# A change to a kernel

A Trainium2 kernel in raw Bass. Each change is traced through the code before it is run; then its result is given, and at the end why.

## The inputs

From the reference program:

~~~python
kernel_name = 'mk_xattn_ffn_d2_seqx_r4_843b65'
~~~

The reference program's inputs, by name, type and shape:

~~~text
x: float32 [2, 512, 256]
ctx_1024: float32 [2, 1024, 256]
fside_Bx16xSxS2_0: float32 [2, 16, 512, 1024]
fside_SxS2_0: float32 [512, 1024]
mask_1x1xSxS2_bk1: bool [1, 1, 512, 1024]
mask_BxS2_bf0: bool [2, 1024]
L0_xattn_Wq: float32 [256, 256]
L0_xattn_bq: float32 [256]
L0_xattn_Wk: float32 [256, 256]
L0_xattn_bk: float32 [256]
L0_xattn_Wv: float32 [256, 256]
L0_xattn_bv: float32 [256]
L0_xattn_Wo: float32 [256, 256]
L0_xattn_bo: float32 [256]
L0_ffn_router_w: float32 [256, 8]
L0_ffn_w0_kernel: float32 [8, 256, 1368]
L0_ffn_w1_kernel: float32 [8, 256, 1368]
L0_ffn_wo_kernel: float32 [8, 1368, 256]
L1_xattn_Wq: float32 [256, 256]
L1_xattn_bq: float32 [256]
L1_xattn_Wk: float32 [256, 256]
L1_xattn_bk: float32 [256]
L1_xattn_Wv: float32 [256, 256]
L1_xattn_bv: float32 [256]
L1_xattn_Wo: float32 [256, 256]
L1_xattn_bo: float32 [256]
L1_ffn_conf_w: float32 [8, 256]
L1_ffn_conf_b: float32 [8]
L1_ffn_gate_w: float32 [8, 1024, 256]
L1_ffn_up_w: float32 [8, 1024, 256]
L1_ffn_down_w: float32 [8, 256, 1024]
L1_ffn_wealth: float32 [8]
~~~

## The kernel

This version passes the check below. Parts that the changes do not touch are left out, as marked.

~~~python
from contextlib import ExitStack, contextmanager
import concourse.bass as bass
from concourse import mybir
F32 = mybir.dt.float32
BF16 = mybir.dt.bfloat16
U8 = mybir.dt.uint8
U32 = mybir.dt.uint32
I32 = mybir.dt.int32
ALU = mybir.AluOpType
ACT = mybir.ActivationFunctionType
AX = mybir.AxisListType
P = 128
B, SQ, SK, D = 2, 512, 1024, 256
NH, DH = 16, 16
TOK = B * SQ
NT = TOK // P
DT = D // P
QT = SQ // P
KT = SK // P
HG = 4
NG = NH // HG
E0, H0, CAP = 8, 1368, 32
# ... lines 23 to 30 left out
STACK = 6 * DH
N_DMA = 6
PADROW = STACK
# ... lines 34 to 39 stand in the diff
    def __init__(self, nc, t):
        self.nc, self.t, self.sems = nc, t, []
    def sem(self, name):
        s = self.nc.alloc_semaphore(name=name)
        self.sems.append(s)
        return s
    @contextmanager
    def stage(self):
# ... lines 48 to 52 left out
            self.nc.all_engine_barrier()
# ... lines 54 to 59 stand in the diff
    nc = pr.nc
    nc.gpsimd.memset(pr.ident[:], 0.0).then_inc(zero, 1)
# ... lines 62 to 77 left out
class RowPass:
    def __init__(self, pr, c, l, m, tag):
        self.pr, self.l, self.m = pr, l, m
        self.junk = pr.sb(c, f"junk{tag}", [P, 2, 512], F32)
        self.ps = pr.banks(c, f"s_ps{tag}", 2)
        self.ready, self.done = pr.sem(f"s_ready{tag}"), pr.sem(f"mx_done{tag}")
        self.step = pr.sem(f"row_step{tag}")
    def scores(self, pe, jobs):
        for u, j in jobs:
            i, b = divmod(u, B)
            h, half, qt = j // 8, j % 8 // 4, j % 4
            pe.wait_ge(self.done, u * 32 + j + 1)
            pe.matmul(self.ps[:, j % 2], stack(self.pr.Q[b], MROW, i % 2, h, slice(qt * P, (qt + 1) * P)),
                      stack(self.pr.K[b], MROW, i % 2, h, slice(half * 512, (half + 1) * 512)),
                      start=True, stop=True).then_inc(self.ready, 1)
# ... lines 93 to 107 left out
def row_plan(before):
    after = [(u, j) for u in range(1, NU) for j in range(32)]
    plan = {(-1, 0): after[:before]}
    at = before
    for u in range(NU):
        for kt in range(KT):
            n = 32 * u + 4 * (kt + 1) + AHEAD
            if u == 0:
                n = before + -(-(32 + AHEAD - before) * (kt + 1) // KT)
            plan[u, kt] = after[at:n]
            at = max(at, n)
    return plan
# ... lines 120 to 124 left out
        self.pr, self.l, self.m, self.first = pr, l, m, first
        self.junk = pr.sb(c, f"junk{l}", [P, self.BANKS, 512], F32)
        self.ps = pr.banks(c, f"s_ps{l}", self.BANKS)
        self.ready, self.done = pr.sem(f"s_ready{l}"), pr.sem(f"mx_done{l}")
# ... lines 129 to 151 left out
    def scores(self, pe, jobs):
        for u, j in jobs:
            i, b = divmod(u, B)
            h, half, qt = j // 8, j % 8 // 4, j % 4
            self.free(pe, "job", u, j)
            pe.matmul(self.ps[:, self.bank("job", u, j)],
                      stack(self.pr.Q[b], MROW, i % 2, h, slice(qt * P, (qt + 1) * P)),
                      stack(self.pr.K[b], MROW, i % 2, h, slice(half * 512, (half + 1) * 512)),
                      start=True, stop=True).then_inc(self.ready, 1)
# ... lines 161 to 178 left out
    def cut(self, pool, u, b, c2):
        k = (u - self.first) * 2 + c2
        pool.wait_ge(self.done, u * 32 + 16 * (c2 + 1))
        if k >= 2:
            pool.wait_ge(self.row_done, k - 1)
        split_max(self.pr, pool, self.m, b, c2, k, self.chain, self.cut_done)
    def turn(self, pe, u, c2):
        pe.wait_ge(self.cut_done, (u - self.first) * 2 + c2 + 1)
        self.free(pe, "turn", u, c2)
        out = self.ps[:, self.bank("turn", u, c2)].bitcast(BF16)
        for q in range(2 * QT):
            mm = pe.transpose(out[STACK:ROWS, q * P:(q + 1) * P], self.m.mpart[:, c2, q], self.pr.ident_bf[:])
        mm.then_inc(self.turned, 1)
# ... lines 192 to 213 left out
class FirstMax:
    def __init__(self, pr, c, m):
        self.pr, self.m = pr, m
# ... lines 217 to 222 left out
    def cut(self, pool, row, c2):
        pool.wait_ge(row.done, 2 + 16 * (c2 + 1))
        split_max(self.pr, pool, self.m, 0, c2, c2, self.chain, self.cut_done)
    def turn(self, pe, c2):
        pe.wait_ge(self.cut_done, c2 + 1)
        if c2:
            pe.wait_ge(self.row_done, 1)
        for q in range(2 * QT):
            mm = pe.transpose(self.ps[STACK:ROWS, q * P:(q + 1) * P], self.m.mpart[:, c2, q], self.pr.ident_bf[:])
        mm.then_inc(self.turned, 1)
    def write(self, act, c2):
        act.wait_ge(self.turned, c2 + 1)
        self.pr.nc.scalar.activation(self.pr.Q[0][STACK:ROWS, 0, 2 * c2:2 * c2 + 2].rearrange("p h q -> p (h q)"),
                                     self.ps[STACK:ROWS, :], ACT.Copy).then_inc(self.row_done, 1)
def opening(pr, m):
# ... lines 238 to 248 stand in the diff
        mcol = pr.sb(c, "mask_cols", [P, KT, SQ // 4], U32)
        k_parts = pr.sb(c, "k_parts", [P, 3, DT, B * SK], BF16)
# ... lines 251 to 257 stand in the diff
        var, root, rstd = (pr.sb(c, f"an0_{x}", [P, NT], F32) for x in ("var", "root", "rstd"))
        kq_ps = pr.banks(c, "kq_ps", 3)
        v_ps = pr.banks(c, "v_ps", 2)
# ... lines 261 to 269 stand in the diff
        s_rstd, s_y, s_tr, s_yT = (pr.sem(f"an0_{x}") for x in ("rstd_done", "y", "tr", "yT"))
# ... lines 271 to 294 stand in the diff
                def tokens(i):
# ... lines 296 to 303 left out
                for b in range(B):
                    sp.dma_start(pr.K[b][STACK:ROWS].rearrange("p s h k -> p (s h) k"),
                                 const[:].unsqueeze(1).broadcast_to([4, 2 * HG, SK])).then_inc(const_in, 16)
                    sp.dma_start(pr.Q[b][PADROW:PADROW + 1].rearrange("p s h q -> p (s h) q"),
# ... lines 308 to 357 stand in the diff
                g = nc.gpsimd
# ... lines 359 to 368 left out
                def low(n):
# ... lines 370 to 372 left out
                    g.tensor_tensor(part(n, 2), rest[:, n % 3], part(n, 1), ALU.subtract).then_inc(lo_done, 1)
                for n in range(NA):
                    low(n)
                g.iota(pr.desc[:], pattern=[[-1, 8]], base=8, channel_multiplier=0,
# ... lines 377 to 384 stand in the diff
                    pool.wait_ge(lo_done, n - 2)
# ... lines 386 to 403 stand in the diff
                                pe.wait_ge(s_yT, 2 * (ch + 1))
                            if 3 <= n < NA + 3:
                                pe.wait_ge(rest_done, n - 2)
                            elif n >= NA + 3:
                                pe.wait_ge(full_done, n - 2 - NA)
                                pe.wait_ge(hi_done, n - 2)
# ... lines 410 to 413 left out
                def turn(half):
                    for j in range(2):
                        pe.wait_ge(s_y, 4 * half + 2 * j + 2)
                        if half:
                            pe.wait_ge(s_yT, j + 1)
                        for i in range(2):
                            for k in range(DT):
                                mm = pe.transpose(v_ps[:, j, (k * 2 + i) * P:(k * 2 + i + 1) * P],
                                                  pr.y[:, 4 * half + 2 * j + i, k * P:(k + 1) * P], pr.ident[:])
                        mm.then_inc(s_tr, 1)
# ... lines 424 to 431 stand in the diff
                    mm.then_inc(v_ready, 1)
# ... lines 433 to 438 left out
                cell(2)
                turn(1)
# ... lines 441 to 471 stand in the diff
                                  t["ctxT"][:, cols].rearrange("(t p) n -> p t n", p=P)).then_inc(ctx_in[i], 16)
# ... lines 473 to 476 left out
                def turned_out(j):
                    act.wait_ge(s_tr, j + 1)
# ... lines 479 to 491 stand in the diff
                        act.wait_ge(drest_done, n - NA - 1)
                    a.activation(full[:, n % 2], kq_ps[:, n % 3], ACT.Identity, bias=bias(n)).then_inc(full_done, 1)
                def middle(n):
                    if n < NA:
                        act.wait_ge(rest_done, n + 1)
# ... lines 497 to 504 stand in the diff
                turned_out(1)
# ... lines 506 to 515 left out
                high(4)
# ... lines 517 to 534 stand in the diff
                v = nc.vector
# ... lines 536 to 557 left out
                def normalise(half):
                    dve.wait_ge(s_rstd, 5 * half + 5)
                    for i in range(half * NT // 2, (half + 1) * NT // 2):
                        v.tensor_scalar(pr.y[:, i], pr.x[:, i], mv[:, i, 0:1], rstd[:, i:i + 1],
                                        ALU.subtract, ALU.mult).then_inc(s_y, 1)
                def remainder(n):
                    dve.wait_ge(hi_done, n + 1)
                    if n >= 3:
                        dve.wait_ge(lo_done, n - 2)
                    v.scalar_tensor_tensor(out=rest[:, n % 3], in0=kq_ps[:, n % 3], scalar=bias(n), in1=part(n, 0),
# ... lines 568 to 580 stand in the diff
                normalise(1)
                dve.wait_ge(wq_done, 1)
                for n in range(2, NA):
                    remainder(n)
# ... lines 585 to 596 stand in the diff
        self.mv = pr.sb(c, f"{tag}_mv", [P, NT, 2], F32)
# ... lines 598 to 604 left out
        nc, pr = self.pr.nc, self.pr
# ... lines 606 to 624 left out
    def tensor(self, pe, ps, use=None):
# ... lines 626 to 638 left out
    def scalar(self, act, ps, between=None):
        act.wait_ge(self.s_var, 1)
        self.pr.nc.scalar.activation(self.root[:], self.var[:], ACT.Sqrt).then_inc(self.s_root, 1)
        if between:
            between()
        for j in range(NT // 2):
            act.wait_ge(self.s_tr, j + 1)
            self.pr.nc.scalar.activation(self.pr.yT[:, :, 2 * j * P:2 * (j + 1) * P],
                                         ps[:, j % 2].rearrange("p (k n) -> p k n", k=DT),
                                         ACT.Copy).then_inc(self.s_yT, 1)
def by_head(w):
    return w.rearrange("p k (g h d) -> p (k g) h d", h=HG, d=DH)
def by_inner(w):
    return w.rearrange("p k (g d h) -> p (k g) h d", h=HG, d=DH)
def bias_in(eng, dst, src, done):
    for i in range(2):
        at = slice(i * HG * DH, (i + 1) * HG * DH)
        eng.dma_start(dst[at], src[at].rearrange("(h d) t -> d h t", h=HG)).then_inc(done, 16)
# ... lines 657 to 660 left out
def k_stack(pr, sp, l, i, b):
    src = scratch(pr, "k_scr", l, i, b, SK).rearrange("d p h k -> d p (h k)")
    for r, n, part in K_ROWS:
        sp.dma_start(pr.K[b][r * DH:(r + n) * DH, bass.ds(i % 2, 1)].rearrange("r o h k -> r (o h k)"),
                     src[:, part:part + 1].broadcast_to([DH, n, HG * SK])).then_inc(pr.load[l][b], 16)
def q_stack(pr, sp, l, i, b):
    src = scratch(pr, "q_scr", l, i, b, SQ).rearrange("d p h k -> d p (h k)")
# ... lines 668 to 678 stand in the diff
    for p in range(3):
        sp.dma_start(dst[:, p], m.q_parts[at:at + HG * DH, p, i // 2, b * SQ:(b + 1) * SQ]).then_inc(m.q_out[i][b], 16)
class Queries:
    CH = TOK // 512
    NQ = DT * CH
    def __init__(self, pr, c, m, prob, tps, qps):
        self.pr, self.m, self.tps, self.qps = pr, m, tps, qps
        self.norm = NormSteps(pr, c, "an1")
        self.bq = pr.sb(c, "bq1", [P, DT], F32)
        self.bq4 = pr.sb(c, "bq41", [P, DT], F32)
        flat = prob[:].rearrange("p i h q -> p (i h q)")
        self.wq_raw, self.wq = (flat[:, i * 512:(i + 1) * 512].rearrange("p (t n) -> p t n", t=DT) for i in range(2))
        self.full, self.rest = (flat[:, i * 1024:(i + 1) * 1024].rearrange("p (i n) -> p i n", i=2) for i in (1, 2))
# ... lines 692 to 694 left out
        self.b4, self.ready, self.full_done, self.hi_done = (pr.sem(f"{x}1") for x in ("bq4_", "q_ready", "q_full_", "q_hi"))
        self.rest_done, self.mid_done, self.lo_done, self.s_pad = (
            pr.sem(f"{x}1") for x in ("q_rest_", "q_mid", "q_lo", "s_pad"))
    def part(self, n, p):
        dt, ch = divmod(n, self.CH)
# ... lines 700 to 707 left out
        pr, m, t = self.pr, self.m, self.pr.t
# ... lines 709 to 745 left out
        def middle(n):
            act.wait_ge(self.rest_done, n + 1)
            a.activation(self.part(n, 1), self.rest[:, n % 2], ACT.Copy).then_inc(self.mid_done, 1)
# ... lines 749 to 767 left out
    def vector(self, dve):
        v = self.pr.nc.vector
        def low(n):
# ... lines 771 to 785 left out
def attend(pr, l, m):
    nc, t = pr.nc, pr.t
    with pr.stage() as c:
# ... lines 789 to 795 stand in the diff
        x_bias = pr.sem(f"x_bias{l}")
        st_ready, exp_done, pv_done = (pr.sem(f"{x}{l}") for x in ("st_ready", "exp_done", "pv_done"))
        pool_step, sp_step = (pr.sem(f"{x}_step{l}") for x in ("pool", "sp"))
        evac_done, v_copied = (pr.sem(f"{x}{l}") for x in ("evac_done", "v_copied"))
        v_ready, v_read, v_sum = (pr.sem(f"{x}{l}") for x in ("v1_ready", "v1_read", "v1_sum"))
# ... lines 801 to 806 left out
        with nc.Block() as block:
            @block.sync
            def _(sp):
# ... lines 810 to 824 left out
                for u in range(2 * B, NU):
                    sp.wait_ge(st_ready, (u - 3) * 16)
# ... lines 827 to 832 stand in the diff
                    sp.wait_ge(cut_out, 48)
            @block.gpsimd
            def _(pool):
# ... lines 836 to 861 left out
                if l == 1:
# ... lines 863 to 875 left out
                    row.cut(pool, 0, 0, 1)
# ... lines 877 to 882 stand in the diff
# ... lines 883 to 888 left out
# ... lines 889 to 894 stand in the diff
# ... lines 895 to 920 left out
                def value(n):
                    if n >= 4:
                        pe.wait_ge(v_read, n - 3)
                    else:
                        pe.wait_ge(ask.hi_done, n + 1)
                    for k in range(DT):
                        mm = pe.matmul(st_ps[:, n % 4, 0:D], m.ctx[:, k, n * P:(n + 1) * P], m.wv[:, k],
                                       start=(k == 0), stop=(k == DT - 1))
                    mm.then_inc(v_ready, 1)
# ... lines 930 to 1020 left out
            def _(dve):
                if l == 0:
                    dve.sem_inc(row.done, 32 + len(plan[-1, 0]))
                else:
                    ask.vector(dve)
                    dve.wait_ge(m.rows_in, 16)
                    row.maxima(dve, [(0, j) for j in range(32)])
                for u in range(NU):
                    for kt in range(KT):
                        row.maxima(dve, plan[u, kt])
# ... lines 1031 to 1076 left out
        def _(act):
            for i in range(NT):
                act.wait_ge(t_ready, i + 1)
                if i >= 2:
                    act.wait_ge(y_ready, i - 1)
                nc.scalar.activation(oT[:, i % 2], t_ps[:, i % 2, 0:D].rearrange("p (k n) -> p k n", k=DT),
                                     ACT.Copy).then_inc(t_done, 1)
# ... lines 1084 to 1111 left out
def attention_memory(pr, c, l):
    m = Mem()
    m.vals = pr.sb(c, f"vals_all{l}", [P, B * KT, D], F32)
# ... lines 1115 to 1119 left out
    m.q_out = [[pr.sem(f"q_out{l}{i}{b}") for b in range(B)] for i in range(NG)]
    if l == 0:
        m.bias_hi = pr.sb(c, "bias_hi", [P, KT, SQ], BF16)
    else:
        m.bias3 = pr.sb(c, "bias3", [3 * 32, 4, KT, SQ], BF16)
# ... lines 1125 to 1134 stand in the diff
    with pr.stage() as c:
# ... lines 1136 to 1145 left out
def moe_capacity(pr):
# ... lines 1147 to 1152 stand in the diff
        w2 = [pr.sb(c, f"w2_{s}", [P, NJ, D], F32) for s in range(2)]
# ... lines 1154 to 1162 left out
        with pr.stage() as c1:
            norm = NormSteps(pr, c1, "fn0")
# ... lines 1165 to 1167 left out
            raw, tmp, only, rest = g3("raw"), g3("gate_tmp"), g3("gate_only"), g3("gate_rest")
            first, second, amount = g3("first"), g3("second"), [g3("amount0"), g3("amount1")]
            top, low, gate, where = g2("top"), g2("low"), [g2("gate0"), g2("gate1")], g2("where")
            spot = [pr.sb(c1, f"spot{k}", [P, NT, CAP], F32) for k in range(2)]
            comb = pr.sb(c1, "comb", [P, NT, E0, CAP], F32)
# ... lines 1173 to 1182 stand in the diff
                @block.sync
                def _(sp):
                    sp.dma_start(rw[:], t["router"].rearrange("(t p) e -> p t e", p=P)).then_inc(r_in, 16)
                    load_weights(sp, 0, 0)
                    load_weights(sp, 1, 1)
                @block.gpsimd
                def _(pool):
                    norm.pool(pool)
                @block.tensor
                def _(pe):
                    def logits(j):
                        pe.wait_ge(r_in, 16)
                        pe.wait_ge(norm.s_yT, j + 1)
                        for g in (2 * j, 2 * j + 1):
                            for k in range(DT):
# ... lines 1198 to 1218 stand in the diff
                        if j >= 2:
                            pe.wait_ge(ct_done, j - 1)
                        for i in range(2):
                            for h in range(2):
                                mm = pe.transpose(tps[:, j % 2, (h * 2 + i) * P:(h * 2 + i + 1) * P],
                                                  comb[:, 2 * j + i, 4 * h:4 * h + 4].rearrange("p e c -> p (e c)"),
                                                  pr.ident[:])
# ... lines 1226 to 1238 stand in the diff
                def _(dve):
# ... lines 1240 to 1306 left out
        y_ps = pr.banks(c, "moe_y_ps", 2)
# ... lines 1308 to 1313 stand in the diff
                def results_out(e):
                    sp.wait_ge(e_copied, e + 3)
                    sp.dma_start(t["e_scr"][e].rearrange("(r p) m -> p r m", p=P),
                                 eout[:, e]).then_inc(e_out[e // (E0 - 1)], 16)
# ... lines 1318 to 1323 stand in the diff
                    for s in range(2):
# ... lines 1325 to 1328 left out
                sp.wait_ge(e_out[0], 16 * (E0 - 1))
                for e in range(E0 - 1):
                    results_in(e)
# ... lines 1332 to 1337 stand in the diff
                    for s in range(2):
# ... lines 1339 to 1366 left out
            def _(act):
                with act.Fori(0, E0 // 2) as i:
                    for s in range(2):
                        e = i * 2 + s
                        for j, (h0, hn) in enumerate(HJ):
                            act.wait_ge(h_ready, e * NJ + j + 1)
                            if j >= 4:
                                act.wait_ge(hid_done, e * NJ + j - 3)
                            nc.scalar.activation(act_out[0:hn, j % 4], h_ps[0:hn, j % 4, 0:256],
                                                 ACT.Gelu_apprx_tanh).then_inc(gelu_done, 1)
# ... lines 1377 to 1413 left out
        norm = NormSteps(pr, c, "fn1")
# ... lines 1415 to 1420 left out
        bids, tmp, rank, rest = g3("bids"), g3("bid_tmp"), g3("rank"), g3("bid_rest")
# ... lines 1422 to 1426 left out
        both = lambda name: pr.sb(c, name, [P, 2, NT, E1], F32)
        one, pick = both("one_hot"), both("pick")
        top, low = [g2("bid0"), g2("bid1")], g2("bid_low")
        k2 = lambda name: pr.sb(c, name, [P, 2, NT], F32)
        full, slot_f, spot = (k2(x) for x in ("full_steps", "slot_f", "spot_in"))
        parts, start, end = g1("parts"), g1("start"), g1("end")
        high, low_t = g2("token_high"), g2("token_low")
# ... lines 1434 to 1459 left out
        tps, lps, rps, ips = gu_ps[:, 0:2], gu_ps[:, 2], gu_ps[:, 3], y_ps[:, 0]
# ... lines 1461 to 1466 left out
        OWN = 13
# ... lines 1468 to 1757 left out
def main_program(nc, t):
    with ExitStack() as ctx:
        pr = Prog(nc, t)
        pr.x = pr.sb(ctx, "x_tok", [P, NT, D], F32)
        pr.y = pr.sb(ctx, "y_tok", [P, NT, D], F32)
        pr.stats = pr.sb(ctx, "x_stats", [P, NT, 6], F32)
        pr.yT = pr.sb(ctx, "y_T", [P, DT, TOK], F32)
# ... lines 1765 to 1770 stand in the diff
        pr.desc = pr.sb(ctx, "desc", [P, 8], F32)
        pr.place = pr.sb(ctx, "place", [P, CAP], F32)
# ... lines 1773 to 1829 left out
~~~

## The check

Each version is built for the chip and then run in the instruction-level simulator with its race detector on. The run must end, and the outputs must be finite and agree with the reference within bounds. A version can fail by a data race, a semaphore race, a deadlock, NaN or inf, wrong values, a read of memory that it has not written, or a refusal by the build. The simulator fills memory that was never written with NaN and refuses most reads of bytes that still belong to an earlier tile.

## Change 1, to the kernel above

~~~diff
--- before.py
+++ after.py
@@ -34,6 +34,7 @@
 MROW = STACK + 1
 ROWS = STACK + 4
 AHEAD = 12
+EARLY = 4
 TURN_AT = (3, 6)
 NU = NG * B
 class Prog:
@@ -54,6 +55,20 @@
         self.sems = outer
     def sb(self, ctx, name, shape, dt):
         return ctx.enter_context(self.nc.sbuf_tensor(name, shape, dt))
+    def late_ctx(self):
+        return self.K[0][:].rearrange("p s h k -> p (s h k)").bitcast(F32).rearrange("p (t n) -> p t n", t=DT)
+    def late_wk(self):
+        both = self.V[0][:].rearrange("p k h d -> p (k h d)").rearrange("p (i t n) -> p i t n", i=2, t=DT)
+        return both[:, 0], both[:, 1]
+    def late_parts(self):
+        low = self.K[0][:].rearrange("p s h k -> p (s h k)").rearrange("p (i t n) -> p i t n", i=2, t=DT)[:, 0]
+        return [self.Q[0][:].rearrange("p s h q -> p (s h q)").rearrange("p (t n) -> p t n", t=DT),
+                self.Q[1][:].rearrange("p s h q -> p (s h q)").rearrange("p (t n) -> p t n", t=DT), low]
+    def late_part(self, n, p):
+        dt, ch = divmod(n, 4)
+        return self.late_parts()[p][:, dt, ch * 512:(ch + 1) * 512]
+    def late_full(self, n):
+        return self.K[1][:].rearrange("p s h k -> p (s h k)").bitcast(F32)[:, n * 512:(n + 1) * 512]
     def banks(self, ctx, name, n):
         return ctx.enter_context(self.nc.psum_tensor(name, [P, n, 512], F32))
 def identities(pr, pool, zero, done):
@@ -238,11 +253,9 @@
     nc, t = pr.nc, pr.t
     with pr.stage() as c:
         ctxT = pr.sb(c, "ctxT", [P, DT, B * SK], F32)
-        wk_raw1 = pr.sb(c, "wk_raw1", [P, DT, D], F32)
-        wk = pr.sb(c, "wk", [P, 2, DT, D], F32)
-        bk = pr.sb(c, "bk", [P, 2, DT], F32)
+        wk = pr.sb(c, "wk", [P, DT, D], F32)
+        bk = pr.sb(c, "bk", [P, DT], F32)
         wv = pr.sb(c, "wv", [P, DT, D], F32)
-        bv = pr.sb(c, "bv", [P, D], F32)
         wq = pr.sb(c, "wq0", [P, DT, D], F32)
         bq = pr.sb(c, "bq0", [P, DT], F32)
         mrow = pr.sb(c, "mask_rows", [P, QT, SK // 4], U32)
@@ -251,7 +264,6 @@
         m.q_parts = pr.sb(c, "q_parts0", [P, 3, DT, TOK], BF16)
         full = pr.sb(c, "kq_full", [P, 2, 512], F32)
         wk_raw, wq_raw = ([full[:, i].rearrange("p (k n) -> p k n", k=DT) for i in range(2)])
-        wk_raw = [wk_raw, wk_raw1[:]]
         rest = pr.sb(c, "kq_rest", [P, 3, 512], F32)
         const = pr.sb(c, "stack_const", [4, SK], BF16)
         mv = pr.sb(c, "an0_mv", [P, NT, 2], F32)
@@ -261,9 +273,9 @@
         row = RowPass(pr, c, 0, m, "_first")
         top = FirstMax(pr, c, m)
         x_in = [pr.sem(f"x_in{i}") for i in range(2)]
-        wk_in = [pr.sem(f"wk_in{l}") for l in range(2)]
+        wk_in = pr.sem("wk_in")
         ctx_in = [pr.sem(f"ctx_in{i}") for i in range(4)]
-        wk_done = [pr.sem(f"wk_done{l}") for l in range(2)]
+        wk_done = pr.sem("wk_done")
         wq_in, wv_in, m_in, const_in = (pr.sem(x) for x in ("wq_in", "wv_in", "m_in", "const_in"))
         id_zero, id_done, const_done, wq_done = (pr.sem(x) for x in ("id_zero", "id_done", "const_done", "wq_done"))
         s_stats, s_mv, s_var, s_root = (pr.sem(f"an0_{x}") for x in ("stats", "mv_done", "var_done", "root_done"))
@@ -271,24 +283,24 @@
         ready, hi_done, rest_done = pr.sem("kq_ready"), pr.sem("kq_hi_done"), pr.sem("kq_rest_done")
         full_done, drest_done = pr.sem("kq_full_done"), pr.sem("kq_drest_done")
         mid_done, lo_done = pr.sem("kq_mid_done"), pr.sem("kq_lo_done")
-        v_ready, v_done = pr.sem("v_ready"), pr.sem("v_done")
-        k_out = [[[pr.sem(f"k_out{l}{i}{b}") for b in range(B)] for i in range(NG)] for l in range(2)]
-        cells = [("k", 0, 0, 0), ("k", 0, 0, 1), ("q", 0, 0, 0), ("k", 0, 0, 2), ("k", 0, 0, 3), ("q", 0, 0, 1)]
-        cells += [("k", 0, 1, ch) for ch in range(4)] + [("q", 0, 1, 0), ("q", 0, 1, 1)]
-        cells += [("k", 1, dt, ch) for dt in range(DT) for ch in range(4)]
+        v_ready, v_done, v_kept, v_sum = (pr.sem(x) for x in ("v_ready", "v_done", "v_kept", "v_sum"))
+        k_out = [[pr.sem(f"k_out{i}{b}") for b in range(B)] for i in range(NG)]
+        cells = [("k", 0, 0), ("k", 0, 1), ("q", 0, 0), ("k", 0, 2), ("k", 0, 3), ("q", 0, 1)]
+        cells += [("q", 1, 0), ("q", 1, 1)] + [("k", 1, ch) for ch in range(4)]
         NC = len(cells)
-        NA = 6
+        NA = 8
+        OWN = 4
         NV = B * KT
-        JOBS = [(0, j) for j in range(32)] + [(1, j) for j in range(AHEAD)]
-        PER = 3
+        JOBS = [(0, j) for j in range(32)]
+        NEXT = [(1, j) for j in range(EARLY)]
         def part(n, p):
-            kind, l, dt, ch = cells[n]
+            kind, dt, ch = cells[n]
             return (k_parts if kind == "k" else m.q_parts)[:, p, dt, ch * 512:(ch + 1) * 512]
         def bias(n):
-            kind, l, dt, ch = cells[n]
-            return bk[:, l, dt:dt + 1] if kind == "k" else bq[:, dt:dt + 1]
+            kind, dt, ch = cells[n]
+            return bk[:, dt:dt + 1] if kind == "k" else bq[:, dt:dt + 1]
         def jobs_of(r):
-            return JOBS[PER * r:PER * (r + 1)] if r < NC - NA - 1 else JOBS[PER * r:]
+            return JOBS[5 * r:5 * r + 5] if r < 4 else JOBS[20 + 3 * (r - 4):23 + 3 * (r - 4)]
         with nc.Block() as block:
             @block.sync
             def _(sp):
@@ -308,50 +320,43 @@
                                  const[1:2, 0:SQ].unsqueeze(1).broadcast_to([1, 2 * HG, SQ])).then_inc(const_in, 16)
                 sp.wait_ge(ctx_in[1], 16)
                 sp.dma_start(wv[:], t["wvT0"].rearrange("(t p) n -> p t n", p=P)).then_inc(wv_in, 16)
-                sp.dma_start(bv[:], t["bv0"].partition_broadcast(P)).then_inc(wv_in, 16)
+                sp.dma_start(m.bv[:], t["bv0"].partition_broadcast(P)).then_inc(wv_in, 16)
                 sp.dma_start(mrow[:], t["mask"].rearrange("(t p) k -> p t k", p=P)).then_inc(m_in, 16)
                 sp.dma_start(mcol[:], t["maskT"].rearrange("(t p) k -> p t k", p=P)).then_inc(m_in, 16)
-                sp.dma_start(wk_raw[1], t["wkT1"].rearrange("(t p) n -> p t n", p=P)).then_inc(wk_in[1], 16)
-                bias_in(sp, bk[:, 1], t["bk1"], wk_in[1])
                 def split_done(n):
                     sp.wait_ge(hi_done, n + 1)
                     sp.wait_ge(mid_done, n + 1)
                     sp.wait_ge(lo_done, n + 1)
-                def k_out_of(l, i, b, last):
+                def k_out_of(i, b, last):
                     split_done(last)
-                    keys_out(pr, sp, l, k_parts, k_out[l], i, b)
+                    keys_out(pr, sp, 0, [k_parts[:, p] for p in range(3)], k_out[i][b], i, b)
                 def q_out_of(i, b, last):
                     split_done(last)
                     queries_out(pr, sp, 0, m, i, b)
-                k_out_of(0, 0, 0, 1)
+                k_out_of(0, 0, 1)
                 q_out_of(0, 0, 2)
-                sp.wait_ge(k_out[0][0][0], 48)
+                sp.wait_ge(k_out[0][0], 48)
                 k_stack(pr, sp, 0, 0, 0)
                 sp.wait_ge(m.q_out[0][0], 48)
                 q_stack(pr, sp, 0, 0, 0)
-                k_out_of(0, 0, 1, 4)
+                k_out_of(0, 1, 4)
                 q_out_of(0, 1, 5)
-                sp.wait_ge(k_out[0][0][1], 48)
+                sp.wait_ge(k_out[0][1], 48)
                 k_stack(pr, sp, 0, 0, 1)
                 sp.wait_ge(m.q_out[0][1], 48)
                 q_stack(pr, sp, 0, 0, 1)
                 for b in range(B):
-                    k_out_of(0, 1, b, 2 + 2 * b)
+                    k_out_of(1, b, 4)
                     q_out_of(1, b, 5)
                 for b in range(B):
                     for i in (2, 3):
-                        k_out_of(0, i, b, 7 + 2 * b)
+                        q_out_of(i, b, 6 + b)
                 for b in range(B):
                     for i in (2, 3):
-                        q_out_of(i, b, 10 + b)
-                for dt in range(DT):
-                    for b in range(B):
-                        for i in (2 * dt, 2 * dt + 1):
-                            k_out_of(1, i, b, 12 + 4 * dt + 2 * b + 1)
+                        k_out_of(i, b, 9 + 2 * b)
                 for i in range(NG):
                     for b in range(B):
-                        for l in range(2):
-                            sp.wait_ge(k_out[l][i][b], 48)
+                        sp.wait_ge(k_out[i][b], 48)
                         sp.wait_ge(m.q_out[i][b], 48)
             @block.gpsimd
             def _(pool):
@@ -377,8 +382,6 @@
                        allow_small_or_imprecise_dtypes=True)
                 g.iota(pr.place[:], pattern=[[1, CAP]], base=0, channel_multiplier=0,
                        allow_small_or_imprecise_dtypes=True)
-                pool.wait_ge(wk_in[1], 48)
-                g.tensor_copy(by_inner(wk[:, 1]), by_head(wk_raw[1])).then_inc(wk_done[1], 1)
                 for n in range(NA, NC):
                     pool.wait_ge(full_done, n - NA + 1)
                     pool.wait_ge(hi_done, n + 1)
@@ -386,18 +389,23 @@
                     g.tensor_tensor(rest[:, n % 3], full[:, n % 2], part(n, 0), ALU.subtract).then_inc(drest_done, 1)
                     if n > NA:
                         low(n - 1)
-                    if n - NA in (7, 12):
-                        top.cut(pool, row, (n - NA) // 12)
+                    if n == NA + 2:
+                        top.cut(pool, row, 0)
                 low(NC - 1)
+                pool.wait_ge(v_kept, NV // 2 - OWN)
+                g.tensor_tensor(m.vals[:, OWN:NV // 2], m.vals[:, OWN:NV // 2],
+                                m.bv[:].unsqueeze(1).broadcast_to([P, NV // 2 - OWN, D]), ALU.add).then_inc(v_sum, 1)
+                top.cut(pool, row, 1)
+                pool.wait_ge(v_sum, 1)
             @block.tensor
             def _(pe):
                 def cell(n, ks=range(DT)):
-                    kind, l, dt, ch = cells[n]
-                    w, src = (wk[:, l], ctxT) if kind == "k" else (wq, pr.yT)
+                    kind, dt, ch = cells[n]
+                    w, src = (wk, ctxT) if kind == "k" else (wq, pr.yT)
                     for k in ks:
                         if k == 0:
                             if kind == "k":
-                                pe.wait_ge(wk_done[l], 1)
+                                pe.wait_ge(wk_done, 1)
                                 pe.wait_ge(ctx_in[ch], 16)
                             else:
                                 pe.wait_ge(wq_done, 2)
@@ -424,8 +432,10 @@
                 def value(n):
                     if n < 2:
                         pe.wait_ge(s_yT, 3 + n)
+                    elif n < OWN + 2:
+                        pe.wait_ge(v_done, n - 1)
                     else:
-                        pe.wait_ge(v_done, n - 1)
+                        pe.wait_ge(v_kept, n - OWN - 1)
                     for k in range(DT):
                         mm = pe.matmul(v_ps[:, n % 2, 0:D], ctxT[:, k, n * P:(n + 1) * P], wv[:, k],
                                        start=(k == 0), stop=(k == DT - 1))
@@ -441,31 +451,40 @@
                 cell(3)
                 cell(4)
                 cell(5)
+                cell(6)
+                cell(7)
                 pe.wait_ge(wv_in, 32)
-                for n in range(NV // 2):
+                for n in range(OWN):
                     value(n)
+                pe.wait_ge(const_in, 16 * 2 * B)
+                pe.wait_ge(pr.load[0][0], 16 * N_DMA)
                 for r in range(NC - NA):
                     jobs = jobs_of(r)
+                    row.scores(pe, jobs[:2])
                     cell(NA + r, (0,))
-                    if r == 0:
-                        pe.wait_ge(const_in, 16 * 2 * B)
-                        pe.wait_ge(pr.load[0][0], 16 * N_DMA)
-                    if (1, 0) in jobs:
-                        pe.wait_ge(pr.load[0][1], 16 * N_DMA)
+                    row.scores(pe, jobs[2:4])
+                    cell(NA + r, (1,))
+                    row.scores(pe, jobs[4:])
+                    value(OWN + r)
+                for r in range(4):
+                    jobs = jobs_of(4 + r)
                     row.scores(pe, jobs[:1])
-                    cell(NA + r, (1,))
+                    value(2 * OWN + 2 * r)
                     row.scores(pe, jobs[1:])
-                    if r == 9:
+                    value(2 * OWN + 2 * r + 1)
+                    if r == 1:
                         top.turn(pe, 0)
-                for n in range(NV // 2, NV):
-                    value(n)
-                    if n == NV // 2 + 2:
-                        top.turn(pe, 1)
+                pe.wait_ge(pr.load[0][1], 16 * N_DMA)
+                row.scores(pe, NEXT[:3])
+                top.turn(pe, 1)
+                row.scores(pe, NEXT[3:])
+                for n in range(4):
+                    pe.matmul(v_ps[:, 0, 0:D], pr.ident[:], ctxT[:, 0, 0:D], start=True, stop=True)
             @block.scalar
             def _(act):
                 a = nc.scalar
-                act.dma_start(wk_raw[0], t["wkT0"].rearrange("(t p) n -> p t n", p=P)).then_inc(wk_in[0], 16)
-                bias_in(act, bk[:, 0], t["bk0"], wk_in[0])
+                act.dma_start(wk_raw, t["wkT0"].rearrange("(t p) n -> p t n", p=P)).then_inc(wk_in, 16)
+                bias_in(act, bk, t["bk0"], wk_in)
                 for i in range(4):
                     cols = slice(i * 512, (i + 1) * 512)
                     act.dma_start(ctxT[:, :, cols],
@@ -479,13 +498,9 @@
                     a.activation(pr.yT[:, :, 2 * j * P:2 * (j + 1) * P],
                                  v_ps[:, j % 2].rearrange("p (k n) -> p k n", k=DT), ACT.Copy).then_inc(s_yT, 1)
                 def high(n):
-                    kind, l, dt, ch = cells[n]
                     act.wait_ge(ready, n + 1)
-                    if kind == "q":
+                    if cells[n][0] == "q":
                         act.wait_ge(wq_done, 1)
-                    if l == 1 and ch % 2 == 0:
-                        act.wait_ge(k_out[0][2 * dt][ch // 2], 48)
-                        act.wait_ge(k_out[0][2 * dt + 1][ch // 2], 48)
                     a.activation(part(n, 0), kq_ps[:, n % 3], ACT.Identity, bias=bias(n)).then_inc(hi_done, 1)
                 def whole(n):
                     if n >= NA + 2:
@@ -497,8 +512,8 @@
                     else:
                         act.wait_ge(drest_done, n - NA + 1)
                     a.activation(part(n, 1), rest[:, n % 3], ACT.Copy).then_inc(mid_done, 1)
-                act.wait_ge(wk_in[0], 48)
-                a.activation(by_inner(wk[:, 0]), by_head(wk_raw[0]), ACT.Copy).then_inc(wk_done[0], 1)
+                act.wait_ge(wk_in, 48)
+                a.activation(by_inner(wk[:]), by_head(wk_raw), ACT.Copy).then_inc(wk_done, 1)
                 deviation(0)
                 high(0)
                 turned_out(0)
@@ -517,18 +532,27 @@
                 middle(4)
                 high(5)
                 middle(5)
+                high(6)
+                middle(6)
+                high(7)
+                middle(7)
                 act.wait_ge(m_in, 32)
                 a.activation(m.bias_hi[:], mcol[:].bitcast(U8), ACT.Copy, scale=-BIG)
-                act.wait_ge(wk_in[1], 48)
                 act.wait_ge(wq_done, 2)
+                def value_kept(n):
+                    act.wait_ge(v_ready, n + 1)
+                    a.activation(m.vals[:, n], v_ps[:, n % 2, 0:D], ACT.Copy).then_inc(v_kept, 1)
                 for n in range(NA, NC):
                     high(n)
                     whole(n)
                     if n > NA:
                         middle(n - 1)
-                    if n - NA == 10:
+                    value_kept(OWN + n - NA)
+                middle(NC - 1)
+                for n in range(2 * OWN, NV):
+                    value_kept(n)
+                    if n == 2 * OWN + 4:
                         top.write(act, 0)
-                middle(NC - 1)
                 top.write(act, 1)
             @block.vector
             def _(dve):
@@ -568,13 +592,13 @@
                                            op0=ALU.add, op1=ALU.subtract).then_inc(rest_done, 1)
                 def value_out(n):
                     dve.wait_ge(v_ready, n + 1)
-                    v.tensor_tensor(m.vals[:, n], v_ps[:, n % 2, 0:D], bv[:], ALU.add).then_inc(v_done, 1)
+                    v.tensor_tensor(m.vals[:, n], v_ps[:, n % 2, 0:D], m.bv[:], ALU.add).then_inc(v_done, 1)
                 v.memset(m.mx[:], 0.0).then_inc(row.done, 2)
                 statistics(0)
                 scale(0)
                 normalise(0)
                 statistics(1)
-                dve.wait_ge(wk_in[0], 48)
+                dve.wait_ge(wk_in, 48)
                 remainder(0)
                 scale(1)
                 remainder(1)
@@ -585,12 +609,11 @@
                 dve.wait_ge(m_in, 32)
                 v.tensor_scalar(m.bias_rows[:], mrow[:].bitcast(U8), -BIG, None, ALU.mult)
                 dve.wait_ge(wv_in, 32)
-                for n in range(NV // 2):
+                for n in range(OWN):
                     value_out(n)
-                for r in range(NC - NA):
+                for r in range(8):
                     row.maxima(dve, jobs_of(r))
-                for n in range(NV // 2, NV):
-                    value_out(n)
+                row.maxima(dve, NEXT)
 class NormSteps:
     def __init__(self, pr, c, tag):
         self.pr, self.tag = pr, tag
@@ -668,11 +691,11 @@
     for r, n in Q_ROWS:
         sp.dma_start(pr.Q[b][r * DH:(r + n) * DH, bass.ds(i % 2, 1)].rearrange("r o h k -> r (o h k)"),
                      src[:, 0:n]).then_inc(pr.load[l][b], 16)
-def keys_out(pr, sp, l, parts, done, i, b):
+def keys_out(pr, eng, l, parts, done, i, b):
     dst = scratch(pr, "k_scr", l, i, b, SK)
     at = i % 2 * HG * DH
     for p in range(3):
-        sp.dma_start(dst[:, p], parts[at:at + HG * DH, p, i // 2, b * SK:(b + 1) * SK]).then_inc(done[i][b], 16)
+        eng.dma_start(dst[:, p], parts[p][at:at + HG * DH, i // 2, b * SK:(b + 1) * SK]).then_inc(done, 16)
 def queries_out(pr, sp, l, m, i, b):
     dst = scratch(pr, "q_scr", l, i, b, SQ)
     at = i % 2 * HG * DH
@@ -789,7 +812,7 @@
         K, Q, V, load = pr.K, pr.Q, pr.V, pr.load[l]
         prob = pr.sb(c, f"prob{l}", [P, 2, HG, SQ], F32)
         mx = m.mx
-        plan = row_plan(AHEAD if l == 0 else 0)
+        plan = row_plan(EARLY if l == 0 else 0)
         row = RowRing(pr, c, l, m, 1 - l, plan)
         st_ps = pr.banks(c, f"st_ps{l}", 4)
         o_ps = pr.banks(c, f"o_ps{l}", 1)
@@ -827,6 +850,11 @@
                     passed(sp, sp_step)
                     stacks(*divmod(u, B))
                 if l == 0:
+                    sp.wait_ge(st_ready, (NU - 1) * 16)
+                    sp.dma_start(pr.late_ctx(), t["ctxT"].rearrange("(t p) n -> p t n", p=P)).then_inc(pr.late_in, 16)
+                    sp.wait_ge(pv_done, 2 + (NU - 1) * KT)
+                    sp.dma_start(pr.late_wk()[0], t["wkT1"].rearrange("(t p) n -> p t n", p=P)).then_inc(pr.late_in, 16)
+                    bias_in(sp, pr.late_bk, t["bk1"], pr.late_in)
                     sp.wait_ge(cut_done, KT)
                     for part in range(3):
                         sp.dma_start(t["mask_scr"][part], cparts[:, part]).then_inc(cut_out, 16)
@@ -877,6 +905,9 @@
                     add_bias(3)
                 else:
                     values(0, 0, 0)
+                    nc.gpsimd.tensor_tensor(m.vals[:, KT:], m.vals[:, KT:], m.bv[:].unsqueeze(1).broadcast_to([P, KT, D]),
+                                            ALU.add).then_inc(v_sum, 1)
+                    pool.wait_ge(v_sum, 1)
                 for u in range(NU):
                     if u + 1 < NU:
                         i, b = divmod(u + 1, B)
@@ -889,6 +920,11 @@
                 nc.gpsimd.tensor_tensor(pr.x[:], pr.x[:], m.bo[:].unsqueeze(1).broadcast_to([P, NT, D]),
                                         ALU.add).then_inc(x_bias, 1)
                 pool.wait_ge(x_bias, 1)
+                if l == 0:
+                    raw, wk = pr.late_wk()
+                    pool.wait_ge(pr.late_in, 64)
+                    nc.gpsimd.tensor_copy(by_inner(wk), by_head(raw)).then_inc(x_bias, 1)
+                    pool.wait_ge(x_bias, 2)
             @block.tensor
             def _(pe):
                 pe.sem_inc(pv_done, 2)
@@ -1125,10 +1161,10 @@
     m.wo = pr.sb(c, f"wo{l}", [P, DT, D], F32)
     m.bo = pr.sb(c, f"bo{l}", [P, D], F32)
     m.wo_in = pr.sem(f"wo_in{l}")
+    m.bv = pr.sb(c, f"bv{l}", [P, D], F32)
     if l == 1:
         m.warm = pr.sb(c, "exp_warm", [P, 8], F32)
         m.wv = pr.sb(c, "wv1", [P, DT, D], F32)
-        m.bv = pr.sb(c, "bv1", [P, D], F32)
         m.pad_in, m.ctx_in, m.rows_in, m.bias3_in = (pr.sem(x) for x in ("pad_row_in", "ctx1_in", "rows_in", "bias3_in"))
     return m
 def attention_layer(pr, l):
@@ -1147,6 +1183,7 @@
     nc, t = pr.nc, pr.t
     HJ = [(j * P, min(P, H0 - j * P)) for j in range((H0 + P - 1) // P)]
     NJ = len(HJ)
+    NK = DT * B * SK // 512
     with pr.stage() as c:
         w0 = [pr.sb(c, f"w0_{s}", [P, DT, H0], F32) for s in range(2)]
         w1 = [pr.sb(c, f"w1_{s}", [P, DT, H0], F32) for s in range(2)]
@@ -1173,10 +1210,13 @@
             disp = pr.sb(c1, "disp", [P, NT, E0, CAP], F32)
             tps = pr.banks(c1, "ftr_ps", 2)
             rps = pr.banks(c1, "router_ps", 3)
-            dps = pr.banks(c1, "disp_ps", 2)
+            kps = pr.banks(c1, "late_ps", 3)
+            dps = lambda g: kps[:, (2, 0)[g % 2]]
             r_in, l_ready, x_sub, x_exp = pr.sem("r_in"), pr.sem("l_ready"), pr.sem("x_sub"), pr.sem("x_exp")
             g_step, m1_done, p1_ready, m1k_done, p2_ready = (
                 pr.sem(x) for x in ("g_step", "m1_done", "p1_ready", "m1k_done", "p2_ready"))
+            k_ready, full_done = pr.sem("late_ready"), pr.sem("late_full")
+            ctx, wk = pr.late_ctx(), pr.late_wk()[1]
             prod_done, comb_done, disp_done, ct_ready, ct_done, d_ready, d_done = (
                 pr.sem(x) for x in ("amount_done", "comb_done", "disp_done", "ct_ready", "ct_done", "d_ready", "d_done"))
             with nc.Block() as block:
@@ -1198,21 +1238,41 @@
                                 mm = pe.matmul(rps[:, 0, g * E0:(g + 1) * E0], pr.yT[:, k, g * P:(g + 1) * P], rw[:, k],
                                                start=(k == 0), stop=(k == DT - 1))
                         mm.then_inc(l_ready, 1)
+                    def key_cell(n):
+                        dt, ch = divmod(n, 4)
+                        if n == 0:
+                            pe.wait_ge(pr.late_in, 64)
+                        if n >= 3:
+                            pe.wait_ge(full_done, n - 2)
+                        for k in range(DT):
+                            mm = pe.matmul(kps[:, n % 3], wk[:, k, dt * P:(dt + 1) * P],
+                                           ctx[:, k, ch * 512:(ch + 1) * 512], start=(k == 0), stop=(k == DT - 1))
+                        mm.then_inc(k_ready, 1)
+                    key_cell(0)
+                    key_cell(1)
                     norm.tensor(pe, tps, logits)
+                    key_cell(2)
+                    key_cell(3)
                     pe.wait_ge(m1_done, 1)
                     pe.matmul(rps[:, 1, 0:NT * E0], pr.lower[:], first[:].rearrange("p g e -> p (g e)"),
                               start=True, stop=True).then_inc(p1_ready, 1)
+                    key_cell(4)
+                    key_cell(5)
                     pe.wait_ge(m1k_done, 1)
                     pe.matmul(rps[:, 2, 0:NT * E0], pr.lower[:], second[:].rearrange("p g e -> p (g e)"),
                               start=True, stop=False)
                     pe.matmul(rps[:, 2, 0:NT * E0], pr.ones[:], first[:].rearrange("p g e -> p (g e)"),
                               start=False, stop=True).then_inc(p2_ready, 1)
+                    key_cell(6)
+                    key_cell(7)
                     for g in range(NT):
                         pe.wait_ge(disp_done, g + 1)
                         if g >= 2:
                             pe.wait_ge(d_done, g - 1)
+                        else:
+                            pe.wait_ge(full_done, NK - 2 + g)
                         for k in range(DT):
-                            mm = pe.matmul(dps[:, g % 2, k * 256:(k + 1) * 256], pr.y[:, g, k * P:(k + 1) * P],
+                            mm = pe.matmul(dps(g)[:, k * 256:(k + 1) * 256], pr.y[:, g, k * P:(k + 1) * P],
                                            disp[:, g].rearrange("p e c -> p (e c)"), start=True, stop=True)
                         mm.then_inc(d_ready, 1)
                     for j in range(NT // 2):
@@ -1226,13 +1286,24 @@
                         mm.then_inc(ct_ready, 1)
                 @block.scalar
                 def _(act):
-                    norm.scalar(act, tps)
+                    def key_out(n):
+                        act.wait_ge(k_ready, n + 1)
+                        bias = pr.late_bk[:, n // 4:n // 4 + 1]
+                        nc.scalar.activation(pr.late_part(n, 0), kps[:, n % 3], ACT.Identity, bias=bias)
+                        nc.scalar.activation(pr.late_full(n), kps[:, n % 3], ACT.Identity, bias=bias).then_inc(full_done, 1)
+                    def first_keys():
+                        key_out(0)
+                        key_out(1)
+                    norm.scalar(act, tps, first_keys)
                     act.wait_ge(x_sub, 1)
                     nc.scalar.activation(raw[:], raw[:], ACT.Exp).then_inc(x_exp, 1)
+                    for n in range(2, NK):
+                        key_out(n)
+                    act.wait_ge(full_done, NK)
                     for g in range(NT):
                         act.wait_ge(d_ready, g + 1)
                         nc.scalar.activation(ein[:, :, :, g * CAP:(g + 1) * CAP],
-                                             dps[:, g % 2].rearrange("p (k e c) -> p k e c", k=DT, e=E0),
+                                             dps(g).rearrange("p (k e c) -> p k e c", k=DT, e=E0),
                                              ACT.Copy).then_inc(d_done, 1)
                     act.wait_ge(d_done, NT)
                 @block.vector
@@ -1308,6 +1379,7 @@
         h_ready, gelu_done, hid_done, e_ready = (pr.sem(x) for x in ("h_ready", "gelu_done", "hid_done", "e_ready"))
         e_copied, ec_in, y_ready, y_done = (pr.sem(x) for x in ("e_copied", "ec_in", "my_ready", "my_done"))
         e_out = [pr.sem("e_out_first"), pr.sem("e_out_last")]
+        late_step, late_low, ones_done = (pr.sem(x) for x in ("late_step", "late_low", "ones_done"))
         with nc.Block() as block:
             @block.sync
             def _(sp):
@@ -1318,6 +1390,12 @@
                 def results_in(e):
                     sp.dma_start(ec[e // 4][CAP * (e % 4):CAP * (e % 4 + 1)],
                                  t["e_scr"][e].rearrange("(g c) m -> c g m", c=CAP)).then_inc(ec_in, 16)
+                for dt in range(DT):
+                    for b in range(B):
+                        sp.wait_ge(late_low, 4 * dt + 2 * b + 2)
+                        for i in (2 * dt, 2 * dt + 1):
+                            keys_out(pr, sp, 1, pr.late_parts(), pr.late_out, i, b)
+                sp.wait_ge(pr.late_out, 16 * 3 * NG * B)
                 for b in range(B):
                     k_stack(pr, sp, 1, 0, b)
                 with sp.Fori(1, E0 // 2) as i:
@@ -1332,6 +1410,26 @@
                 results_out(E0 - 1)
                 sp.wait_ge(e_out[1], 16)
                 results_in(E0 - 1)
+            @block.gpsimd
+            def _(pool):
+                g = nc.gpsimd
+                def split(n):
+                    rest = pr.late_full(n)
+                    g.tensor_tensor(rest, rest, pr.late_part(n, 0), ALU.subtract).then_inc(late_step, 1)
+                    pool.wait_ge(late_step, 2 * n + 1)
+                    g.tensor_copy(pr.late_part(n, 1), rest).then_inc(late_step, 1)
+                    pool.wait_ge(late_step, 2 * n + 2)
+                    g.tensor_tensor(pr.late_part(n, 2), rest, pr.late_part(n, 1), ALU.subtract).then_inc(late_low, 1)
+                for n in range(NK):
+                    split(n)
+                g.memset(pr.V[0][:], 1.0).then_inc(ones_done, 1)
+                pool.wait_ge(pr.late_out, 16 * 3 * NG * B)
+                for b in range(B):
+                    pool.wait_ge(ones_done, 2 * b + 1)
+                    g.memset(pr.K[b][STACK:ROWS], 1.0).then_inc(ones_done, 1)
+                    pool.wait_ge(ones_done, 2 * b + 2)
+                    g.memset(pr.Q[b][PADROW:PADROW + 1], 1.0).then_inc(ones_done, 1)
+                pool.wait_ge(ones_done, 2 * B + 1)
             @block.tensor
             def _(pe):
                 with pe.Fori(0, E0 // 2) as i:
@@ -1765,6 +1863,8 @@
         pr.ident = pr.sb(ctx, "ident", [P, P], F32)
         pr.ident_bf = pr.sb(ctx, "ident_bf", [P, P], BF16)
         pr.ident3 = pr.sb(ctx, "ident3", [3 * 32, 32], BF16)
+        pr.late_bk = pr.sb(ctx, "late_bk", [P, DT], F32)
+        pr.late_in, pr.late_out = pr.sem("late_in"), pr.sem("late_out")
         pr.load = [[pr.sem(f"kq_in{l}{b}") for b in range(B)] for l in range(2)]
         pr.lower = pr.sb(ctx, "lower", [P, P], F32)
         pr.ones = pr.sb(ctx, "ones", [P, P], F32)
~~~

### Trace

1. Hunks in order.
- Constants and `Prog`: `EARLY = 4`; the `late_*` views over `K[0]`, `K[1]`, `Q[0]`, `Q[1]`, `V[0]`.
- `opening`, buffers: layer 1's key projection leaves; `wk`, `bk` shrink; `bv` becomes `m.bv`; the semaphores `wk_in`, `wk_done`, `v_kept`, `v_sum`, `k_out` are new or reshaped. 12 cells, `NA = 8`, `OWN = 4`, `JOBS` 32, `NEXT` 4.
- `opening`, SP: new order of key and query stores.
- `opening`, Pool: cut points, and a bias add on `m.vals[:, 4:8]`.
- `opening`, PE: values interleaved with scores, turns moved, four extra matmuls into `v_ps[:, 0, 0:D]`.
- `opening`, ACT: cells 6 and 7, and `value_kept` from `v_ps` to `m.vals`.
- `opening`, DVE: only four `value_out`, then maxima.
- `keys_out` takes a list of parts.
- `attend`: plan from `EARLY`; late loads into `K[0]`, `V[0]`, `late_bk`; bias add on `vals[:, 8:]`; late weight reorder.
- `moe_capacity`, first block: `late_ps` of 3 banks, shared with `dps`, and key cells. Second block: split on Pool, stores, stack reload, ones restored.
- `main_program`: `late_bk`, `late_in`, `late_out`.

2. Cells. 0..5 are as before, 6 and 7 are queries of dt 1, 8..11 are keys of dt 1. Can a PSUM bank be overwritten too soon? `kq_ps` bank is n%3. Cell 8 waits `rest_done` 6, which covers cell 5; cell 10 waits 8, covering cell 7; cell 11 waits `full_done` 1 and `hi_done` 9, both of cell 8. Closed.

3. `full` aliases `wk_raw` and `wq_raw`. The first `whole(8)` comes after `act.wait_ge(wq_done, 2)`, and `wk_raw` was read by ACT's reorder, which produced `wk_done`; PE waits for that before its key cells, and ACT waits for their `ready` before `whole(8)`. `whole(10)` waits `drest_done` 1, the Pool read of full slot 0. Closed.

4. SP stores. Keys i=2,3 of b=0 need cells 8 and 9, with wait index 9; b=1 needs 10 and 11, index 11. Queries i=2,3 use 6+b, which are cells 6 and 7. Each `k_out[i][b]` gets three DMAs, 48. Correct.

5. Job counts. r=0..3 give 5 each (0..19); r=4..7 give 3 each (20..31). DVE runs all eight groups, then `NEXT`. Can `cut(0)` in Pool trip n=10 stall the pipeline? It needs `row.done` 18, that is 16 maxima; job 15 is issued at r=3 before cell 11. PE reaches r=3 after `value(6)`, which needs `v_kept` 1, given by ACT in trip n=8. ACT does not need Pool beyond cell 10 to reach that point. No cycle.

6. `cut(1)` needs `v_kept` 4 and `row.done` 34. Job 31 is issued at the last r, without `turn(1)`. `turn(1)` needs `row_done` 1 from `top.write(act, 0)`, which ACT makes after `value_kept(12)`; PE issues value 12 at r=2, after `turn(0)` at r=1. No cycle here either.

7. `v_ps` bank use by values. The bank is n%2. Values 2..5 wait `v_done` n-1 (value 5 waits 4). From 6 on the wait is `v_kept` ≥ n-OWN-1: value 6 waits 1, the copy of value 4; value 7 waits 2; value 14 waits 9, the copy of 12; value 15 waits 10, the copy of 13. Each wait names the previous occupant of the bank. Closed for the values.

8. The four extra matmuls: `pe.matmul(v_ps[:, 0, 0:D], pr.ident[:], ctxT[:, 0, 0:D], start=True, stop=True)`. The bank is 0; its last occupant is value 14. Its reader is `value_kept(14)`, an ACT copy of `v_ps[:, 0, 0:D]` that raises `v_kept` to 11. Does PE wait for 11 anywhere?
- The last `v_kept` wait on PE is value 15's, at 10.
- Then `pr.load[0][1]`, raised by SP's stack DMAs, whose conditions are splits of cells up to 5 and scratch stores.
- `NEXT[:3]` needs `row.done` 33..35, raised by DVE maxima.
- `turn(1)` needs `cut_done` 2 (Pool, after `v_kept` 4 and `row.done` 34) and `row_done` 1.
- `NEXT[3:]` needs `row.done` 36, from DVE.

9. Could `row_done` 1 carry the order? ACT runs `value_kept(n)` and then `if n == 2 * OWN + 4: top.write(act, 0)`, so the write follows copy 12 and precedes copies 13, 14 and 15. It cannot cover copy 14. The second write, after copy 15, itself needs `turn(1)`, and PE waits for no `row_done` 2. So no printed chain leads from copy 14 to the extra matmuls.

10. Could the helper's left-out body hide an order? `split_max` runs on Pool with `chain` and `cut_done`; the names passed to it give no ACT copy count. The DVE maxima take the job list and the row's own banks. The printed waits leave the pair unordered. The page on PSUM in the Trainium skill says that a TensorE write and a ScalarE read of one bank and quadrant must be kept apart by a semaphore; the hardware does not arbitrate. The matmul also overwrites the very columns that ACT reads. This is a PE write against an ACT read of `v_ps[:, 0, 0:256]`.

11. Remaining places. `row_plan(4)` for u=0 reaches 4+5(kt+1), 44 at the end as before; 24 jobs by kt=3 and 39 by kt=6 cover the 16 and 32 that the two cuts need. The DVE start of 36 matches 32+4.

12. `late_in` totals 16+16+32 = 64, and only 64 is awaited. The `K[0]` load waits `st_ready` 112, units 0..6; unit 7 uses b=1. PE finishes matmuls in issue order, so unit 6's scores are done too. The `V[0]` load waits `pv_done` 58, again units 0..6, if each kt gives one increment as the constant suggests.

13. MoE banks: 2+3+3 = 8. `dps(0)` is bank 2, last used by key 5 and guarded by `full_done` 6; `dps(1)` is bank 0, key 6, guarded by 7. The low parts overlay `K[0]` only in the second block, after ACT's wait for `full_done` 8. `k_stack` waits `late_out` 384, which is 24 DMAs of 16. The memsets of rows 96..99 wait the same count. These close. The contents of `const` row 0 are left out; a constant pad row would shift all scores of a query alike.

14. Weighing. The opening runs before all late work, so step 8 is met first. It holds on every schedule as an unordered pair, since no semaphore connects the two, even if the copy usually finishes earlier. Waits elsewhere balance, so a hang is unlikely. The forecast is a data race on bank 0 of `v_ps`, between the extra matmuls and `value_kept(14)`.

Verdict before the run: it fails with a data race (chance of passing: 8 in 100).

### Result

The version failed with a data race.

~~~text
PsumBankConflict: PSUM bank conflict (core 0): PE WRITE(v_ps) and the earlier Activation READ(v_ps) both use PSUM bank 3, partitions 0-31, and nothing orders them: the earlier instruction is Activation instruction #55 and engine PE is only synchronized with Activation instructions through #54.
Prior Instruction I-658 : ACT Activation wait:S[v_ready]>=15 out=[dt.float32@vals_all0_set+3584:[[4096, 128], [1, 256]]] in=[dt.float32@v_ps_set:[[1024, 128], [1, 256]], 0, 1, 0] func=ActivationFunctionType.Copy  update:S[v_kept]++1
Current Instruction I-547 :  PE Matmult out=[dt.float32@v_ps_set:[[1024, 128], [1, 256]]] in=[dt.float32@ctxT_set:[[4096, 128], [1, 256]], dt.float32@ident_set:[[128, 128], [1, 128]]] start_tensor_calc=True stop_tensor_calc=True tile_size=(128, 128) tile_position=(0, 0) 
~~~

## Trying a fix

Step 8 found it, with step 9 ruling out `row_done`: the Activation wait `v_ready`>=15 marks `value_kept(14)`, Activation #55, and the PE Matmult is an extra one into `v_ps[:, 0, 0:D]`. Synchronization through #54 is value 15's wait for copy 13. The repair must wait for count 11.

~~~diff
--- before.py
+++ after.py
@@ -479,4 +479,5 @@
                 top.turn(pe, 1)
                 row.scores(pe, NEXT[3:])
+                pe.wait_ge(v_kept, NV - OWN - 1)
                 for n in range(4):
                     pe.matmul(v_ps[:, 0, 0:D], pr.ident[:], ctxT[:, 0, 0:D], start=True, stop=True)
~~~

Copy 14 raises `v_kept` to 11, which is `NV - OWN - 1`, so all four matmuls follow the last read of their bank. The wait cannot close a cycle: PE has already issued value 15 and both turns, and ACT reaches copy 14 after the first write alone. Copy 15 reads the other bank. The risk is a later fault hidden so far, in the late key work or in left-out lines, since the first run stopped in the opening. Chance of passing: 72 in 100.

The patched version passed the check.

The pass confirms that count 11 orders all four extra matmuls behind copy 14, and that no later fault stops this check (the patched version was not run on a chip). It cures the fault, since the write now follows the read. It gives up only the overlap of those matmuls with that copy; the filler matmuls and the rest of the change stay.

## Why change 1 failed

The rule that decides the case is on the PSUM page of the Trainium skill: two engines on one bank and quadrant need a semaphore, because the hardware does not arbitrate. Before the change no extra matmuls followed the last values, so no later PE write in `opening` needed the final read of this bank to be over. A chip could lose value 14 or raise the collision error if the two overlap.

The trace in hindsight. The forecast before the run was right. Steps 8 and 9 decided it, and the message agrees with both. Step 10 rested on the left-out body of `split_max`; the result settles that nothing there orders the pair. Steps 11 to 13 name no second fault, and the late work they cover is unchanged by the repair and stands in the patched version, which passed. The contents of `const` row 0 stay unseen, but the patched version passed with them.

To carry over. When matmuls are added to a PSUM bank that another engine also uses, even matmuls whose output nothing reads, find that engine's last access to the bank and quadrants before them. Check that a wait, or a chain of waits through other engines, puts that exact access before the first added matmul, not merely the access before it.
